# A change to a kernel

A Trainium2 kernel in raw Bass. Each change is traced through the code before it is run; then its result is given, and at the end why.

## The inputs

From the reference program:

~~~python
kernel_name = 'mk_prb_d1_jaxref_r4_63addc'
_drawn_inputs = setup_inputs
def setup_inputs(seed: int=0):
    np.random.seed(seed)
    _w = jnp.asarray
    def _L0_attn_setup():
        import jax, jax.numpy as jnp
        import numpy as np
        N_HEADS = 16
        ROPE_BASE = 10000.0
        def _rope(x):
            B, L, H, Dh = x.shape
            half = Dh // 2
            inv_freq = 1.0 / ROPE_BASE ** (jnp.arange(0, half, dtype=jnp.float32) / half)
            ang = jnp.arange(L, dtype=jnp.float32)[:, None] * inv_freq[None, :]
            cos = jnp.concatenate([jnp.cos(ang), jnp.cos(ang)], axis=-1).astype(x.dtype)
            sin = jnp.concatenate([jnp.sin(ang), jnp.sin(ang)], axis=-1).astype(x.dtype)
            cos = cos[None, :, None, :]
            sin = sin[None, :, None, :]
            x1, x2 = (x[..., :half], x[..., half:])
            rot = jnp.concatenate([-x2, x1], axis=-1)
            return x * cos + rot * sin
        key = jax.random.key(seed)
        k1, k2, k3 = jax.random.split(key, 3)
        B, L, D = (2, 512, 256)
        x = jax.random.normal(k1, (B, L, D), dtype=jnp.float32)
        w_qkv = jax.random.normal(k2, (3 * D, D), dtype=jnp.float32) * D ** (-0.5)
        w_out = jax.random.normal(k3, (D, D), dtype=jnp.float32) * D ** (-0.5)
        return {'x': x, 'w_qkv': w_qkv, 'w_out': w_out}
    _L0_attn_in = _L0_attn_setup()
    def _L0_ffn_setup():
        import jax, jax.numpy as jnp
        import numpy as np
        DIM = 256
        HIDDEN = 768
        SCALE = 1.0 / 127.0
        def _dequant(w_int, dtype):
            return w_int.astype(dtype) * jnp.asarray(SCALE, dtype)
        key = jax.random.key(seed)
        k_x, k_g, k_u, k_d = jax.random.split(key, 4)
        x = jax.random.normal(k_x, (4, 512, DIM), dtype=jnp.float32)
        w_gate = jax.random.randint(k_g, (HIDDEN, DIM), -127, 128, dtype=jnp.int32)
        w_up = jax.random.randint(k_u, (HIDDEN, DIM), -127, 128, dtype=jnp.int32)
        w_down = jax.random.randint(k_d, (DIM, HIDDEN), -127, 128, dtype=jnp.int32)
        return {'x': x, 'w_gate': w_gate, 'w_up': w_up, 'w_down': w_down}
    _L0_ffn_in = _L0_ffn_setup()
    _d = {'L0_attn_x': _L0_attn_in['x'], 'L0_attn_w_qkv': _L0_attn_in['w_qkv'], 'L0_attn_w_out': _L0_attn_in['w_out'], 'L0_ffn_w_gate': _L0_ffn_in['w_gate'], 'L0_ffn_w_up': _L0_ffn_in['w_up'], 'L0_ffn_w_down': _L0_ffn_in['w_down']}
    _x0 = _d['L0_attn_x']
    _d['L0_attn_x'] = jax.random.normal(jax.random.fold_in(jax.random.key(seed), 1), (4, 2048, 256), dtype=_x0.dtype)
    del _x0
    return _d
def setup_inputs(seed=0):
    import zlib
    import numpy as np
    out = dict(_drawn_inputs(seed))
    spreads = {}
    factors = {'L0_attn_w_qkv': 8.0, 'L0_attn_w_out': 8.0}
    for name, (base, spread) in spreads.items():
        noise = np.random.default_rng([zlib.crc32(name.encode()), seed]).standard_normal(out[name].shape)
        drawn = base * np.exp(spread * noise) if base else spread * noise
        out[name] = jnp.asarray(drawn.astype(out[name].dtype))
    for name, factor in factors.items():
        out[name] = (out[name] * factor).astype(out[name].dtype)
    return out
~~~

## The kernel

This version passes the check below. Parts that the changes do not touch are left out, as marked.

~~~python
import struct
from contextlib import ExitStack
import concourse.bass as bass
from concourse import mybir
F32 = mybir.dt.float32
BF16 = mybir.dt.bfloat16
F16 = mybir.dt.float16
I32 = mybir.dt.int32
ALU = mybir.AluOpType
ACT = mybir.ActivationFunctionType
AX = mybir.AxisListType
RMAX = bass.bass_isa.ReduceOp.max
P = 128
DH = 16
BANK = 512
TILES = 16
BLK = 4
PARTS = 2
Q_PART = [0, 1, 0]
K_PART = [0, 0, 1]
ROWS = len(Q_PART) * DH
HALF = 64
STAB_PARTS = 3
STAB_STEPS = 5
QK_LOADS = 2 * (2 + 2)
SLOTS = 4
LAG = 3
RING = 3
Y_BUFS = 8
UNROLL = SLOTS * TILES
PRODUCTS = [(0, 0), (0, 1), (1, 0)]
EXACT_PRODUCTS = [(0, 0), (1, 0)]
EPS = 1e-5
QUANT_SCALE = 1.0 / 127.0
X_SCALE = 2.0 ** 11
QK_SCALE = 2.0 ** 3
STAB_ONE = 2.0 ** 15
STAB_ONE_PAIR = struct.unpack("<f", struct.pack("<ee", STAB_ONE, STAB_ONE))[0]
W_SCALE = 2.0 ** 13
H_SCALE = 2.0 ** 10
EXACT_INT = 2.0 ** 11
EXPONENT = 0x7F800000
TWO_EXPONENTS = float(254 << 23)
def layer_program(nc, x, w_qkv, w_out, w_gate, w_up, w_down, cos_tab, sin_tab, ident_in, out, y_dram, qk_dram, inv_dram):
    TOKENS, D = x.shape
    HID = w_gate.shape[0]
    H = D // DH
    KT = D // P
    HT = HID // P
    NT = TOKENS // P
    NBLK = NT // BLK
    HEADS = (TOKENS // (TILES * P)) * H
    SCALE = float(DH) ** -0.5
# ... lines 54 to 58 left out
    def sb(stack, name, shape, dt=F32):
        return stack.enter_context(nc.sbuf_tensor(name, shape, dt))
    def sem(name):
        return keep.enter_context(nc.semaphore(name))
    PAIRS = BLK + HT
    PAIR_BANK = [6, 4, 2, 6, 4, 2, 6, 4, 2, 4]
    DOWN_BANK = [6, 7, 2, 3]
    H_BUFS = 4
    PREFIX = 3
    LN_STEPS = 5 + 3 * 4
    N_STAGED = 2 * KT
    ident = sb(keep, "ident", [P, P])
    identh = sb(keep, "identh", [P, P], F16)
    v_space = sb(keep, "v_space", [P, max(NT * D, (3 * D * D + D * D + 5 * HID * D + (3 * D + 2 * HID) * D) // P)])
    v_all = v_space[:, 0:NT * D].rearrange("p (t h d) -> p t h d", h=H, d=DH)
    woT = sb(keep, "woT", [P, KT, D])
    exp_scale = sb(keep, "exp_scale", [P, 2])
    q_op = sb(keep, "q_op", [P, SLOTS, TILES * P], F16)
    k_op = sb(keep, "k_op", [P, SLOTS, TILES * P], F16)
    v_op = sb(keep, "v_op", [P, 2, TILES, 32])
# ... lines 79 to 82 left out
    zero = sb(keep, "zero", [P, TILES])
    unit = sb(keep, "unit", [P, TILES])
    stab = sb(keep, "stab", [P, P // TILES, TILES], F16)
    stabT = sb(keep, "stabT", [STAB_PARTS * TILES, P], F16)
    sa = ExitStack()
# ... lines 88 to 93 left out
    NROW = 3 * D // P + 2 * HT
# ... lines 95 to 109 left out
    scale_m = sb(sa, "scale_m", [P, 3])
    fix_m = sb(sa, "fix_m", [P, 3])
    cos_t = sb(sa, "cos_t", [P, NT, DH // 2])
    sin_t = sb(sa, "sin_t", [P, NT, DH])
    x_ln = sb(sa, "x_ln", [P, BLK, D])
    x_res = sb(sa, "x_res", [P, BLK, D])
    stats = sb(sa, "stats", [P, BLK, 6])
    mv = sb(sa, "mv", [P, BLK, 2])
    ve = sb(sa, "ve", [P, BLK])
    seed = sb(sa, "seed", [P, BLK], I32)
    rs = sb(sa, "rs", [P, 4, BLK])
    nt_a = sb(sa, "nt_a", [P, 3, BLK])
    nt_b = sb(sa, "nt_b", [P, 3, BLK])
    xn = sb(sa, "xn", [P, BLK, D])
    xnT = sb(sa, "xnT", [P, 2, KT, BLK * P], F16)
    rot_c = sb(sa, "rot_c", [P, 2, 2 * D])
    rot_s = sb(sa, "rot_s", [P, 2, 2 * D])
    qk_rot = sb(sa, "qk_rot", [P, 2, 2 * D])
    parts = sb(sa, "parts", [P, BLK, PARTS, 2 * D], F16)
# ... lines 129 to 133 left out
    n0 = 0
# ... lines 135 to 140 left out
            nat[nm] = nat[nm].bitcast(I32)
        nat[nm] = nat[nm].rearrange("p (t c) -> p t c", c=cols)
        n0 += n
    n16 = NROW * D // 2
    nat16 = v_space[:, n0:n0 + 2 * n16].bitcast(F16).rearrange("p (a t c) -> p a t c", a=2, c=D)
    n0 += 2 * n16
    wdT32 = nat["dT"]
    sa.close()
    sB = ExitStack()
    probs = sb(sB, "probs", [P, 2, TILES * P])
    acc_sb = sb(sB, "acc_sb", [P, 2, BANK])
    sums = sb(sB, "sums", [P, TILES])
    inv_sum = sb(sB, "inv_sum", [P, TILES])
    inv_rows = sb(sB, "inv_rows", [P, BANK])
    oT_first = sb(sB, "oT_first", [P, KT, TILES * P])
    y_in = sb(sB, "y_in", [P, Y_BUFS, BLK, D])
    sB.close()
    def oT_of(n):
        if n == 0:
            return oT_first[:, :, :]
        return v_space[:, (n - 1) * TILES * D:n * TILES * D].rearrange("p (k n) -> p k n", k=KT)
    psum = keep.enter_context(nc.psum_tensor("psum", [P, 8 * BANK], F32))
    def bank(n, cols=BANK):
        return psum[:, n * BANK:n * BANK + cols]
    wqkv_loaded = sem("wqkv_loaded")
    wgate_loaded = sem("wgate_loaded")
    wup_loaded = sem("wup_loaded")
    wdown_loaded = sem("wdown_loaded")
# ... lines 169 to 176 left out
    lo_ready = sem("lo_ready")
    down_ready = sem("down_ready")
    lo_bits_ready = sem("lo_bits_ready")
    wd_full = sem("wd_full")
    wd_saved = sem("wd_saved")
    wt_full = sem("wt_full")
    wt_saved = sem("wt_saved")
    x_loaded = sem("x_loaded")
    xres_loaded = sem("xres_loaded")
    ln_step = sem("ln_step")
    xn_ready = sem("xn_ready")
    xT_full = sem("xT_full")
    xT_saved = sem("xT_saved")
    xlo_ready = sem("xlo_ready")
    pair_full = sem("pair_full")
    pair_used = sem("pair_used")
    silu_ready = sem("silu_ready")
    hhi_ready = sem("hhi_ready")
    hlo_ready = sem("hlo_ready")
    rope_ready = sem("rope_ready")
# ... lines 197 to 205 left out
    b_const = sem("b_const")
# ... lines 207 to 212 left out
    s2_used = sem("s2_used")
    pv_done = sem("pv_done")
# ... lines 215 to 226 left out
    res_ready = sem("res_ready")
    res_out = [sem(f"res_out{b}") for b in range(Y_BUFS)]
    wt_blocks = [(a, j, k) for a in range(2) for k in range(KT) for j in range(3 * D // P)]
    WGQ = len(wt_blocks) // 8
    wt_blocks += [(a, 3 * D // P + m * HT + j, k) for a in range(2) for m in range(2) for k in range(KT) for j in range(HT)]
    WG = len(wt_blocks) // 8
    N1 = HEADS * TILES
    FIRST2 = TILES + LAG
    STAB_AT = TILES + 1
    SAVE_AT = FIRST2 + TILES + 1
    INV_AT = SAVE_AT + 6
    STEPS_B = N1 + (INV_AT - TILES) + 1
    STAB_ITEMS = 2
    HEAD_ITEMS = 4 * TILES + STAB_ITEMS
    assert HEAD_ITEMS % RING == 0
    def head_of(g, at):
        h, r = divmod(g - at, TILES)
        return h if r == 0 and 0 <= h < HEADS else None
    def sequence_of(h):
        n = h >> (H.bit_length() - 1)
        if not isinstance(h, int):
            n.max_val = HEADS // H - 1
        return n
    def before(g, at):
        return min(max((g - at + TILES - 1) // TILES, 0), HEADS)
    def items_before(g):
        return 4 * min(max(g - FIRST2, 0), N1) + STAB_ITEMS * before(g, STAB_AT)
    def extra_items(g):
        return STAB_ITEMS * (head_of(g, STAB_AT) is not None)
    def run_steps(step):
        for c in range(STEPS_B):
            step(c, 0)
    WGF = WG - WGQ
    HI_FIRST = 7
    MAT_MAX_READY, H_INV_READY, SCALES_READY, DOWN_SPLIT, LO_MAX_READY = 5, 13, 20, 29, 31
    NQ = 3 * D // P
    NSPLIT = 2 + 2 * HT
    def split_unit(n):
        if n < 2:
            r0, r1 = ((0, 2 * D // P), (2 * D // P, NQ))[n]
            return nat["qkv"][:, r0:r1, :], scale_m[:, n:n + 1], slice(r0, r1)
        n -= 2
        return (nat["gi" if n < HT else "ui"][:, n % HT:n % HT + 1, :], scale_gu[:, n:n + 1],
                slice(NQ + n, NQ + n + 1))
    block = keep.enter_context(nc.Block())
    @block.sync
    def _(sp):
# ... lines 274 to 277 left out
        sp.dma_start(nat["ui"], w_up.rearrange("(t p) c -> p t c", p=P)).then_inc(wup_loaded, 16)
        sp.dma_start(nat["di"], w_down.rearrange("(t p) c -> p t c", p=P)).then_inc(wdown_loaded, 16)
        sp.dma_start(nat["o"], w_out.rearrange("(t p) c -> p t c", p=P)).then_inc(wout_loaded, 16)
        sp.dma_start(cos_t[:, :, :], cos_tab).then_inc(tables_loaded, 16)
        sp.dma_start(sin_t[:, :, :], sin_tab).then_inc(tables_loaded, 16)
        def load_x(k):
            sp.wait_ge(xn_ready, k)
            sp.dma_start(x_ln[:, :, :], x_blocks[k]).then_inc(x_loaded, 16)
        def block_a(k, left):
            if left >= 2:
                load_x(k + 2)
            sp.wait_ge(partsT_saved, BLK * (k + 1))
            for qg in range(2 * KT):
                dst = qk_dram[qg // KT, :, (qg % KT) * P:(qg % KT + 1) * P, bass.ds(k * (BLK * P), BLK * P)]
                sp.dma_start(dst.rearrange("a r n -> r a n"), staged[:, :, qg, :]).then_inc(staged_out, 16)
            sp.wait_ge(y_ready, BLK * (k + 1))
            sp.dma_start(y_blocks[k], y_blk[:, :, :]).then_inc(y_out, 16)
            if left >= 1:
                sp.dma_start(x_res[:, :, :], x_blocks[k + 1]).then_inc(xres_loaded, 16)
# ... lines 297 to 306 left out
        def load_piece(h, n):
            dst, src = head_pieces(h)[n]
            sp.dma_start(dst, src).then_inc(qk_loaded[h % SLOTS], 16)
        def load_head(h):
            for n in range(QK_LOADS):
                load_piece(h, n)
        sp.dma_start(x_res[:, :, :], x_blocks[0]).then_inc(xres_loaded, 16)
        load_x(1)
        block_a(0, 2)
        for k in range(1, NBLK - 2):
            block_a(k, 2)
            n = 2 * (k - (NBLK - 2 - QK_LOADS))
            if n == 0:
                sp.wait_ge(b_const, 2)
                sp.wait_ge(staged_out, 16 * N_STAGED * (TILES // BLK))
            if n >= 0:
                for m in (n, n + 1):
                    load_piece(m // QK_LOADS, m % QK_LOADS)
        block_a(NBLK - 2, 1)
        block_a(NBLK - 1, 0)
        sp.wait_ge(staged_out, 16 * N_STAGED * NBLK)
        sp.wait_ge(y_out, 16 * NBLK)
        sp.wait_ge(down_full, BLK * NBLK)
        def load_stab(hl, i):
            h = hl + SLOTS * i
            g = TILES * hl + STAB_AT
            sp.wait_ge(s2_used, items_before(g) + STAB_ITEMS + HEAD_ITEMS * SLOTS * i)
            for r in (0, HALF):
                dst = q_op[r + ROWS:r + ROWS + STAB_PARTS, hl % SLOTS, :].rearrange("a (t n) -> a t n", t=TILES)
                sp.dma_start(dst, stabT[:, :]).then_inc(stab_loaded, 16)
        def place_output(h):
# ... lines 338 to 345 left out
            for j in range(4):
                sp.dma_start(inv_rows[32 * j:32 * j + DH, :],
                             inv_dram[:, j * BANK:(j + 1) * BANK].to_broadcast([DH, BANK])).then_inc(inv_spread, 16)
            sp.wait_ge(o_ready, h + 1)
            row = m * DH % P
# ... lines 351 to 353 left out
        def load_y(k):
            b, r = k % Y_BUFS, k // Y_BUFS
            if r >= 1:
                sp.wait_ge(res_out[b], 16 * r)
            sp.dma_start(y_in[:, b], y_blocks[k]).then_inc(yin_loaded[b], 16)
        def store_out(k):
            sp.wait_ge(res_ready, 2 * (k + 1))
            sp.dma_start(out_blocks[k], y_in[:, k % Y_BUFS]).then_inc(res_out[k % Y_BUFS], 16)
# ... lines 362 to 371 left out
        STORED_EARLY = 4
# ... lines 373 to 384 left out
    def _(pe):
# ... lines 386 to 410 left out
        def turn_weights(grp, b):
            for j in range(8):
                a, r, c = wt_blocks[8 * grp + j]
                mm = pe.transpose(bank(b).bitcast(F16)[:, j * P:(j + 1) * P], nat16[:, a, r, c * P:(c + 1) * P], identh[:, :])
            mm.then_inc(wt_full, 1)
# ... lines 416 to 457 left out
        def block_a(k, last, ffn_products):
            if k > 0:
                for t in range(BLK):
                    qkv(k, t)
            for j in range(HT):
                a = take_pair(k, BLK + j)
                for w, dst in ((wgT, a), (wuT, a + 1)):
                    for c in range(KT):
                        for n, (xp, wp) in enumerate(ffn_products):
                            mm = pe.matmul(bank(dst), w[:, wp, c, j * P:(j + 1) * P], xnT[:, xp, c, :],
                                           start=(c == 0 and n == 0), stop=(c == KT - 1 and n == len(ffn_products) - 1))
                mm.then_inc(pair_full, 1)
                if 1 <= j <= BLK:
                    t = j - 1
                    pe.wait_ge(parts_ready, BLK * k + t + 1)
                    if t < 2:
                        pe.wait_ge(xT_saved, KT * (k + 1))
                        pe.wait_ge(xlo_ready, KT * (k + 1))
                    else:
                        pe.wait_ge(partsT_saved, BLK * k + t - 1)
                    turned = bank(t % 2).bitcast(F16)
                    for n in range(PARTS * 2 * KT):
                        a, qg = divmod(n, 2 * KT)
                        mm = pe.transpose(turned[:, n * P:(n + 1) * P], parts[:, t, a, qg * P:(qg + 1) * P], identh[:, :])
                    mm.then_inc(partsT_full, 1)
            if not last:
                turn_x(k + 1, False)
            def down(t, hidden):
                for j in hidden:
                    for n, (hp, wp) in enumerate(ffn_products):
                        mm = pe.matmul(bank(DOWN_BANK[t], D), hT[:, hp, j, t * P:(t + 1) * P], wdT[:, wp, j, :],
                                       start=(j == 0 and n == 0), stop=(j == HT - 1 and n == len(ffn_products) - 1))
                return mm
            for n in (HT - 2, HT - 1, HT):
                pe.wait_ge(hhi_ready, HT * k + n)
                pe.wait_ge(hlo_ready, HT * k + n)
                if n == HT - 1:
                    pe.wait_ge(pair_used, PAIRS * (k + 1) - 1)
                for t in range(PREFIX):
                    mm = down(t, range(HT - 2) if n == HT - 2 else [n - 1])
                    if n == HT:
                        mm.then_inc(down_full, 1)
            for t in range(PREFIX, BLK):
                down(t, range(HT)).then_inc(down_full, 1)
        def blocks_a(ffn_products):
            block_a(0, False, ffn_products)
            for k in range(1, NBLK - 1):
                block_a(k, False, ffn_products)
            block_a(NBLK - 1, True, ffn_products)
# ... lines 507 to 510 left out
        with pe.Else():
            blocks_a(PRODUCTS)
        pe.wait_ge(b_const, 6)
        pe.wait_ge(y_ready, BLK * NBLK)
        pe.wait_ge(partsT_saved, BLK * NBLK)
        def project(q):
            k, t = divmod(q, BLK)
            if q == 0:
                pe.wait_ge(s1_used, 2 * N1)
            if t == 0:
                pe.wait_ge(o_placed, 64 * H * (k // BLK + 1))
            if k >= 2 and t % 2 == 0:
                pe.wait_ge(res_ready, 2 * (k - 2) + t // 2 + 1)
            tok = k % BLK * BLK + t
            for c in range(KT):
                mm = pe.matmul(psum[:, 2 * (k % 2) * BANK + t * D:2 * (k % 2) * BANK + (t + 1) * D],
                               oT_of(k // BLK)[:, c, tok * P:(tok + 1) * P], woT[:, c, :], start=(c == 0), stop=(c == KT - 1))
            if t % 2 == 1:
                mm.then_inc(proj_full, 1)
        def max_half(c, i, half):
            hl, t = divmod(c, TILES)
            if t == 0 and half == 0:
                pe.wait_ge(qk_loaded[hl % SLOTS], 16 * QK_LOADS * (hl // SLOTS + 1 + i))
            n = 2 * c + half
            if n >= 2:
                pe.wait_ge(s1_used, n - 1 + 2 * UNROLL * i)
            s = hl % SLOTS
            for j in range(2):
                cols = (2 * half + j) * BANK
                r = HALF * j
                mm = pe.matmul(bank(2 * half + j), q_op[r:r + ROWS, s, t * P:(t + 1) * P], k_op[r:r + ROWS, s, cols:cols + BANK],
                               start=True, stop=True)
            mm.then_inc(s1_full, 1)
        def step(c, i):
            item = items_before(c)
            def take_bank(item):
                if item >= RING:
                    pe.wait_ge(s2_used, item - RING + 1 + HEAD_ITEMS * SLOTS * i)
                return 4 + item % RING
            if c < N1:
                max_half(c, i, 0)
            h = head_of(c, STAB_AT)
            if h is not None:
                pe.wait_ge(stab_step, STAB_STEPS * (h + 1 + SLOTS * i))
                b = take_bank(item)
                pe.transpose(bank(b).bitcast(F16)[:, 0:P], stab[:, :, :].rearrange("p a t -> p (a t)"),
                             identh[:, :]).then_inc(s2_full, STAB_ITEMS)
                item += STAB_ITEMS
            g2 = c - FIRST2
            def weigh_v(g3):
                if 0 <= g3 < N1:
                    h, t = divmod(g3, TILES)
                    if t == 0:
                        pe.wait_ge(v_ready, h + 1 + SLOTS * i)
                        if h >= 1:
                            pe.wait_ge(acc_saved, h + SLOTS * i)
                    pe.wait_ge(s2_used, items_before(c - 1) + extra_items(c - 1) + 4 + HEAD_ITEMS * SLOTS * i)
                    for j in range(4):
                        mm = pe.matmul(bank(7)[32 * j:32 * j + 32, :], v_op[:, h % 2, t, :], probs[:, g3 % 2, j * BANK:(j + 1) * BANK],
                                       start=(t == 0), stop=(t == TILES - 1), tile_position=(0, 32 * j))
                    mm.then_inc(pv_done, 1)
            for j in range(4):
                if j == 2 and c < N1:
                    max_half(c, i, 1)
                if j == 3:
                    weigh_v(g2 - 1)
                if 0 <= g2 < N1:
                    h, t = divmod(g2, TILES)
                    if t == 0 and j == 0:
                        pe.wait_ge(stab_loaded, 32 * (h + 1 + SLOTS * i))
                    b = take_bank(item)
                    r = HALF * (j % 2)
                    e = r + ROWS + STAB_PARTS
                    pe.matmul(bank(b), k_op[r:e, h % SLOTS, t * P:(t + 1) * P], q_op[r:e, h % SLOTS, j * BANK:(j + 1) * BANK],
                              start=True, stop=True).then_inc(s2_full, 1)
                    item += 1
            if c > N1:
                project(c - N1 - 1)
        run_steps(step)
        for q in range(STEPS_B - N1 - 1, NBLK * BLK):
            project(q)
    @block.scalar
    def _(act):
        def x_hi(k):
            for c in range(KT):
                act.wait_ge(xT_full, KT * k + c + 1)
                nc.scalar.activation(xnT[:, 0, c, :], bank(c), ACT.Copy, scale=X_SCALE).then_inc(xT_saved, 1)
        x_hi(0)
        act.wait_ge(wd_full, 1)
        nc.scalar.activation(woT[:, :, :].rearrange("p k e -> p (k e)"), bank(0), ACT.Copy).then_inc(wd_saved, 1)
        act.wait_ge(wd_full, 2)
        act.wait_ge(prep, H_INV_READY)
        for j in range(HT):
            nc.scalar.activation(wdT32[:, j, :], psum[:, BANK + j * D:BANK + (j + 1) * D], ACT.Copy,
                                 scale=h_inv[:, j:j + 1]).then_inc(wd_saved, 1)
        def split_hi(n):
            src, sc, rows = split_unit(n)
            nc.scalar.activation(nat16[:, 0, rows, :], src, ACT.Copy, scale=sc).then_inc(hi_ready, 1)
        wq_flat = wq16[:, :, :].rearrange("p a n -> p (a n)")
        wf_flat = wf16[:, :, :].rearrange("p a n -> p (a n)")
        def weights_out(grp):
            act.wait_ge(wt_full, grp + 1)
            dst, n, b = (wq_flat, grp, 4 + grp) if grp < WGQ else (wf_flat, grp - WGQ, (grp - WGQ) % 2)
            nc.scalar.activation(dst[:, n * 8 * P:(n + 1) * 8 * P], bank(b).bitcast(F16), ACT.Copy).then_inc(wt_saved, 1)
        act.wait_ge(prep, SCALES_READY)
        for n in range(2 + HI_FIRST):
            split_hi(n)
# ... lines 618 to 623 left out
        def h_hi(k, j):
            act.wait_ge(pair_used, PAIRS * k + BLK + j + 1)
            nc.scalar.activation(hT[:, 0, j, :], h32[:, j % H_BUFS, :], ACT.Copy).then_inc(hhi_ready, 1)
        def hi_part(k, t):
            act.wait_ge(qk_ready, BLK * k + t + 1)
            if not (isinstance(k, int) and k == 0):
                act.wait_ge(partsT_full, BLK * k)
            nc.scalar.activation(parts[:, t, 0, :], qk_rot[:, t % 2, :], ACT.Copy).then_inc(part_hi, 1)
        def block_a(k, last):
            def gate(j):
                act.wait_ge(pair_full, PAIRS * k + BLK + j + 1)
                nc.scalar.activation(silu[:, j % 2, :], bank(PAIR_BANK[BLK + j]), ACT.Silu,
                                     scale=gate_fix[:, j:j + 1]).then_inc(silu_ready, 1)
            def stage(t):
                if t == 0 and k > 0:
                    act.wait_ge(staged_out, 16 * N_STAGED * k)
                act.wait_ge(partsT_full, BLK * k + t + 1)
                nc.scalar.activation(staged[:, :, :, t * P:(t + 1) * P],
                                     bank(t % 2).bitcast(F16).rearrange("p (a q n) -> p a q n", a=PARTS, q=2 * KT),
                                     ACT.Copy).then_inc(partsT_saved, 1)
            hi_part(k, 0)
            hi_part(k, 1)
            gate(0)
            hi_part(k, 2)
            gate(1)
            stage(0)
            h_hi(k, 0)
            hi_part(k, 3)
            gate(2)
            stage(1)
            h_hi(k, 1)
            gate(3)
            stage(2)
            h_hi(k, 2)
            gate(4)
            stage(3)
            h_hi(k, 3)
            h_hi(k, 4)
            gate(5)
            h_hi(k, 5)
            if not last:
                x_hi(k + 1)
# ... lines 666 to 668 left out
        block_a(NBLK - 1, True)
        act.wait_ge(down_full, BLK * NBLK)
        act.wait_ge(y_ready, BLK * NBLK)
        act.wait_ge(y_out, 16 * NBLK)
        act.wait_ge(staged_out, 16 * N_STAGED * NBLK)
        act.wait_ge(prep, SCALES_READY)
        to_score = act.alloc_register("to_score")
        act.reg_load(to_score, exp_scale[0:1, 1:2].bitcast(I32))
        def step(c, i):
            item = items_before(c)
            def arrived(item, n=1):
                act.wait_ge(s2_full, item + n + HEAD_ITEMS * SLOTS * i)
                return 4 + item % RING
            h = head_of(c, SAVE_AT)
            if h is not None:
                act.wait_ge(pv_done, TILES * (h + 1 + SLOTS * i))
                if h >= 2:
                    act.wait_ge(o_placed, 64 * (h - 1 + SLOTS * i))
                nc.scalar.activation(acc_sb[:, h % 2, :], bank(7), ACT.Copy).then_inc(acc_saved, 1)
            h = head_of(c, STAB_AT)
            if h is not None:
                if h >= 1:
                    act.wait_ge(stab_loaded, 32 * (h + SLOTS * i))
                b = arrived(item, STAB_ITEMS)
                nc.scalar.activation(stabT[:, :], bank(b).bitcast(F16)[0:STAB_PARTS * TILES, 0:P], ACT.Copy).then_inc(s2_used, STAB_ITEMS)
                item += STAB_ITEMS
            g2 = c - FIRST2
            if 0 <= g2 < N1:
                if g2 >= 2:
                    act.wait_ge(pv_done, g2 - 1 + UNROLL * i)
                for j in range(4):
                    b = arrived(item)
                    nc.scalar.activation(probs[:, g2 % 2, j * BANK:(j + 1) * BANK], bank(b), ACT.Exp,
                                         scale=to_score).then_inc(s2_used, 1)
                    item += 1
        run_steps(step)
    @block.gpsimd
    def _(pool):
        pool.wait_ge(ident_loaded, 16)
        nc.gpsimd.tensor_copy(identh[:, :], ident[:, :]).then_inc(identh_ready, 1)
        k_words = k_op[:, :, :].rearrange("p s n -> p (s n)").bitcast(F32)
        pool.wait_ge(identh_ready, 1)
        nc.gpsimd.memset(k_words[32:HALF, :], STAB_ONE_PAIR).then_inc(b_const, 1)
        pool.wait_ge(b_const, 1)
        nc.gpsimd.memset(k_words[HALF + 32:P, :], STAB_ONE_PAIR).then_inc(b_const, 1)
        pool.wait_ge(wdown_loaded, 16)
        pool.wait_ge(b_const, 2)
        nc.gpsimd.tensor_copy(nat["d"], nat["di"]).then_inc(down_float, 1)
        pool.wait_ge(down_float, 1)
        nc.gpsimd.memset(v_op[:, :, :, DH:32], 1.0).then_inc(b_const, 1)
        pool.wait_ge(b_const, 3)
        nc.gpsimd.memset(stab[:, :, :], 0.0).then_inc(b_const, 1)
        pool.wait_ge(b_const, 4)
        nc.gpsimd.memset(zero[:, :], 0.0).then_inc(b_const, 1)
        pool.wait_ge(b_const, 5)
        nc.gpsimd.memset(unit[:, :], 1.0 / STAB_ONE).then_inc(b_const, 1)
        pool.wait_ge(b_const, 6)
        pool.wait_ge(prep, MAT_MAX_READY)
        pool.wait_ge(identh_ready, 1)
        pool.wait_ge(down_float, 1)
        nc.gpsimd.partition_all_reduce(mat_max[:, 1, :], mat_max[:, 0, :], P, RMAX).then_inc(mat_reduced, 1)
        pool.wait_ge(down_ready, 1)
        pool.wait_ge(mat_reduced, 1)
        nc.gpsimd.partition_all_reduce(down_max[:, 1, :], down_max[:, 0, :], P, RMAX).then_inc(mat_reduced, 1)
        pool.wait_ge(prep, LO_MAX_READY)
        pool.wait_ge(mat_reduced, 2)
        nc.gpsimd.partition_all_reduce(lo_max[:, 2, 0:1], lo_max[:, 1, 0:1], P, RMAX).then_inc(lo_bits_ready, 1)
        def qk_sum(k, t):
            pool.wait_ge(rope_ready, BLK * k + t + 1)
            if t >= 2 or not (isinstance(k, int) and k == 0):
                pool.wait_ge(parts_ready, BLK * k + t - 1)
            nc.gpsimd.tensor_tensor(qk_rot[:, t % 2, :], rot_c[:, t % 2, :], rot_s[:, t % 2, :],
                                    ALU.add).then_inc(qk_ready, 1)
        def lo_part(k, t):
            pool.wait_ge(part_hi, BLK * k + t + 1)
            nc.gpsimd.tensor_tensor(parts[:, t, 1, :], qk_rot[:, t % 2, :], parts[:, t, 0, :],
                                    ALU.subtract).then_inc(parts_ready, 1)
        def h_lo(k, j):
            pool.wait_ge(hhi_ready, HT * k + j + 1)
            nc.gpsimd.tensor_tensor(hT[:, 1, j, :], h32[:, j % H_BUFS, :], hT[:, 0, j, :], ALU.subtract).then_inc(hlo_ready, 1)
        def block_a(k):
            qk_sum(k, 0)
            qk_sum(k, 1)
            lo_part(k, 0)
            qk_sum(k, 2)
            lo_part(k, 1)
            qk_sum(k, 3)
            lo_part(k, 2)
            h_lo(k, 0)
            lo_part(k, 3)
            h_lo(k, 1)
            for j in range(2, HT - 1):
                h_lo(k, j)
        block_a(0)
        for k in range(1, NBLK):
            block_a(k)
        pool.wait_ge(down_full, BLK * NBLK)
        pool.wait_ge(y_ready, BLK * NBLK)
        pool.wait_ge(y_out, 16 * NBLK)
        pool.wait_ge(staged_out, 16 * N_STAGED * NBLK)
        nc.gpsimd.memset(inv_rows[:, :], 0.0).then_inc(rows_cleared, 1)
        def split_max(h, first):
            n = STAB_STEPS * h
            pool.wait_ge(max_ready, h + 1)
            nc.gpsimd.tensor_tensor(neg_unit[:, :], neg_max[:, :], unit[:, :], ALU.mult).then_inc(stab_step, 1)
            if not first:
                pool.wait_ge(stab_loaded, 32 * h)
            pool.wait_ge(stab_step, n + 1)
            nc.gpsimd.tensor_tensor(stab[:, 0, :], neg_unit[:, :], zero[:, :], ALU.add).then_inc(stab_step, 1)
            pool.wait_ge(stab_step, n + 2)
            nc.gpsimd.tensor_tensor(neg_rem[:, :], neg_unit[:, :], stab[:, 0, :], ALU.subtract).then_inc(stab_step, 1)
            pool.wait_ge(stab_step, n + 3)
            nc.gpsimd.tensor_tensor(stab[:, 1, :], neg_rem[:, :], zero[:, :], ALU.add).then_inc(stab_step, 1)
            pool.wait_ge(stab_step, n + 4)
            nc.gpsimd.tensor_tensor(stab[:, 2, :], neg_rem[:, :], stab[:, 1, :], ALU.subtract).then_inc(stab_step, 1)
        def copy_v(h):
            if h >= 2:
                pool.wait_ge(pv_done, TILES * (h - 1))
            n, m = divmod(h, H)
            src = v_all[:, n * TILES:(n + 1) * TILES, m:m + 1, :].rearrange("p t a d -> p t (a d)")
            nc.gpsimd.tensor_copy(v_op[:, h % 2, :, 0:DH], src).then_inc(v_ready, 1)
        def divide(h):
            u = h % 2
            pool.wait_ge(acc_saved, h + 1)
            pool.wait_ge(inv_spread, 64 * (h + 1))
            nc.gpsimd.tensor_tensor(acc_sb[:, u, :], acc_sb[:, u, :], inv_rows[:, :], ALU.mult).then_inc(o_ready, 1)
        for h in range(HEADS):
            copy_v(h)
            split_max(h, h == 0)
            if h >= 1:
                divide(h - 1)
        divide(HEADS - 1)
    @block.vector
    def _(dve):
        def row_stats(k):
            dve.wait_ge(x_loaded, 16 * (k + 1))
            for t in range(BLK):
                ins = nc.vector.bn_stats(stats[:, t, :], x_ln[:, t, :])
            ins.then_inc(ln_step, 1)
        def ln_steps(k, n):
            count = [LN_STEPS * k + n]
            def done(ins):
                count[0] = count[0] + 1
                ins.then_inc(ln_step, 1)
            def wait():
                dve.wait_ge(ln_step, count[0])
            return done, wait
        def ln_seed(k):
            done, wait = ln_steps(k, 1)
            wait()
            for t in range(BLK):
                ins = nc.vector.bn_aggr(mv[:, t, :], stats[:, t, :])
            done(ins)
            wait()
            done(nc.vector.tensor_scalar(ve[:, :], mv[:, :, 1], EPS, None, ALU.add))
            wait()
            done(nc.vector.tensor_scalar(seed[:, :], ve[:, :].bitcast(I32), 1, None, ALU.logical_shift_right))
            wait()
            done(nc.vector.tensor_scalar(rs[:, 0, :].bitcast(I32), seed[:, :], -1.0, float(0x5F3759DF), ALU.mult, ALU.add))
            wait()
        def ln_newton(k, r):
            done, wait = ln_steps(k, 5 + 4 * r)
            done(nc.vector.tensor_tensor(nt_a[:, r, :], rs[:, r, :], rs[:, r, :], ALU.mult))
            wait()
            done(nc.vector.tensor_tensor(nt_b[:, r, :], nt_a[:, r, :], ve[:, :], ALU.mult))
            wait()
            done(nc.vector.tensor_scalar(nt_a[:, r, :], nt_b[:, r, :], -0.5, 1.5, ALU.mult, ALU.add))
            wait()
            done(nc.vector.tensor_tensor(rs[:, r + 1, :], rs[:, r, :], nt_a[:, r, :], ALU.mult))
            wait()
        def normalise(k, first):
            if not first:
                dve.wait_ge(xT_full, KT * k)
            for t in range(BLK):
                ins = nc.vector.tensor_scalar(xn[:, t, :], x_ln[:, t, :], mv[:, t, 0:1], rs[:, 3, t:t + 1],
                                              ALU.subtract, ALU.mult)
            ins.then_inc(xn_ready, 1)
        def x_lo(k, c):
            dve.wait_ge(xT_saved, KT * k + c + 1)
            nc.vector.scalar_tensor_tensor(xnT[:, 1, c, :], bank(c), X_SCALE, xnT[:, 0, c, :], ALU.mult,
                                           ALU.subtract).then_inc(xlo_ready, 1)
        row_stats(0)
        ln_seed(0)
        for r in range(3):
            ln_newton(0, r)
        normalise(0, True)
        count = [0]
        def step_done(ins):
            count[0] += 1
            ins.then_inc(prep, 1)
        def wait_prep():
            dve.wait_ge(prep, count[0])
        def powers(dst_pow, dst_inv, src):
            step_done(nc.vector.tensor_scalar(dst_pow.bitcast(I32), src.bitcast(I32), EXPONENT, None, ALU.bitwise_and))
            wait_prep()
            step_done(nc.vector.tensor_scalar(dst_inv.bitcast(I32), dst_pow.bitcast(I32), -1.0, TWO_EXPONENTS, ALU.mult, ALU.add))
# ... lines 865 to 900 left out
        def split_lo(n):
            src, sc, rows = split_unit(n)
            dve.wait_ge(hi_ready, n + 1)
            nc.vector.scalar_tensor_tensor(nat16[:, 1, rows, :], src, sc, nat16[:, 0, rows, :], ALU.mult,
                                           ALU.subtract).then_inc(lo_ready, 1)
# ... lines 906 to 932 left out
        def rope(k, t):
            dve.wait_ge(pair_full, PAIRS * k + t + 1)
            if t >= 2 or not (isinstance(k, int) and k == 0):
                dve.wait_ge(qk_ready, BLK * k + t - 1)
            G = 2 * H
            a, b = PAIR_BANK[t], PAIR_BANK[t] + 1
            qk = bank(a).rearrange("p (g s f) -> p g s f", g=G, s=2)
            rc = rot_c[:, t % 2, :].rearrange("p (g s f) -> p g s f", g=G, s=2)
            rsn = rot_s[:, t % 2, :].rearrange("p (g s f) -> p g s f", g=G, s=2)
            tile = k * BLK + t
            HF = DH // 2
            cos = cos_t[:, bass.ds(tile, 1), :].rearrange("p a f -> p (a f)")
            sin = sin_t[:, bass.ds(tile, 1), :].rearrange("p a f -> p (a f)")
            for s in range(2):
                nc.vector.tensor_tensor(rc[:, :, s, :], qk[:, :, s, :], cos.unsqueeze(1).to_broadcast([P, G, HF]), ALU.mult)
            for s in range(2):
                ins = nc.vector.tensor_tensor(rsn[:, :, s, :], qk[:, :, 1 - s, :],
                                              sin[:, s * HF:(s + 1) * HF].unsqueeze(1).to_broadcast([P, G, HF]), ALU.mult)
            ins.then_inc(rope_ready, 1)
            nc.vector.tensor_scalar(v_all[:, bass.ds(tile, 1), :, :].rearrange("p a h d -> p (a h d)"), bank(b, D), fix_m[:, 1:2],
                                    None, ALU.mult).then_inc(pair_used, 1)
        def gate_up(k, j):
            dve.wait_ge(silu_ready, HT * k + j + 1)
            dve.wait_ge(pair_full, PAIRS * k + BLK + j + 1)
            if j >= H_BUFS:
                dve.wait_ge(hlo_ready, HT * k + j - H_BUFS + 1)
            elif not (isinstance(k, int) and k == 0):
                dve.wait_ge(hlo_ready, HT * k)
            nc.vector.scalar_tensor_tensor(h32[:, j % H_BUFS, :], bank(PAIR_BANK[BLK + j] + 1), h_fix[:, j:j + 1], silu[:, j % 2, :],
                                           ALU.mult, ALU.mult).then_inc(pair_used, 1)
        def add_x(k, t):
            dve.wait_ge(down_full, BLK * k + t + 1)
            if t == 0:
                dve.wait_ge(xres_loaded, 16 * (k + 1))
                if not (isinstance(k, int) and k == 0):
                    dve.wait_ge(y_out, 16 * k)
            nc.vector.scalar_tensor_tensor(y_blk[:, t, :], bank(DOWN_BANK[t], D), fix_m[:, 2:3], x_res[:, t, :], ALU.mult,
                                           ALU.add).then_inc(y_ready, 1)
        def block_a(k, left):
            for t in range(BLK):
                rope(k, t)
            if k == 0:
                dve.wait_ge(wt_saved, WG)
            gate_up(k, 0)
            if k == 0:
                row_stats(1)
            gate_up(k, 1)
            if left >= 1:
                ln_seed(k + 1)
                ln_newton(k + 1, 0)
            gate_up(k, 2)
            if left >= 1:
                ln_newton(k + 1, 1)
                ln_newton(k + 1, 2)
            gate_up(k, 3)
            if left >= 1:
                normalise(k + 1, False)
            gate_up(k, 4)
            gate_up(k, HT - 1)
            dve.wait_ge(hhi_ready, HT * (k + 1))
            dve.wait_ge(hlo_ready, HT * (k + 1) - 1)
            nc.vector.tensor_tensor(hT[:, 1, HT - 1, :], h32[:, (HT - 1) % H_BUFS, :], hT[:, 0, HT - 1, :],
                                    ALU.subtract).then_inc(hlo_ready, 1)
            if left >= 1:
                for c in range(KT):
                    x_lo(k + 1, c)
            if left >= 2:
                row_stats(k + 2)
            for t in range(BLK):
                add_x(k, t)
        block_a(0, 2)
        for k in range(1, NBLK - 2):
            block_a(k, 2)
        block_a(NBLK - 2, 1)
        block_a(NBLK - 1, 0)
        dve.wait_ge(b_const, 6)
        def add_y(half):
            k, u = divmod(half, 2)
            b = k % Y_BUFS
            if u == 0:
                dve.wait_ge(yin_loaded[b], 16 * (k // Y_BUFS + 1))
            dve.wait_ge(proj_full, half + 1)
            nc.vector.tensor_tensor(y_in[:, b, 2 * u:2 * u + 2, :], bank(2 * (k % 2) + u).rearrange("p (t d) -> p t d", t=2),
                                    y_in[:, b, 2 * u:2 * u + 2, :], ALU.add).then_inc(res_ready, 1)
        def step(c, i):
            hl, t = divmod(c, TILES)
            h = head_of(c, TILES)
            if h is not None:
                dve.wait_ge(s1_used, 2 * TILES * (h + 1 + SLOTS * i))
                if h >= 1:
                    dve.wait_ge(stab_step, STAB_STEPS * (h + SLOTS * i))
                nc.vector.tensor_reduce(neg_max[:, :], row_max[:, h % 2, :, :], AX.X, ALU.max, negate=True).then_inc(max_ready, 1)
            h = head_of(c, INV_AT)
            if h is not None:
                dve.wait_ge(sums_moved, 64 * (h + 1 + SLOTS * i))
                if h >= 1:
                    dve.wait_ge(inv_stored, 16 * (h + SLOTS * i))
                nc.vector.reciprocal(inv_sum[:, :], sums[:, :]).then_inc(sum_inv, 1)
            if c < N1:
                for half in range(2):
                    dve.wait_ge(s1_full, 2 * c + half + 1 + 2 * UNROLL * i)
                    nc.vector.tensor_reduce(row_max[:, hl % 2, t, half:half + 1], psum[:, 2 * half * BANK:(2 * half + 2) * BANK],
                                            AX.X, ALU.max).then_inc(s1_used, 1)
# ... lines 1036 to 1041 left out
def kernel(**inputs):
# ... lines 1043 to 1052 left out
    unit = np.float32(QK_SCALE / (X_SCALE * W_SCALE))
    cos, sin = cos * unit, sin * unit
    cos = np.tile(cos, (nb, 1)).reshape(n_tok // P, P, half).transpose(1, 0, 2)
    sin = np.tile(np.concatenate([-sin, sin], axis=1), (nb, 1)).reshape(n_tok // P, P, DH).transpose(1, 0, 2)
# ... lines 1057 to 1068 left out
    ins = [nc.dram_tensor(n, a.shape, mybir.dt.from_np(a.dtype), kind="ExternalInput").ap() for n, a in arrays.items()]
    out = nc.dram_tensor("out_y", (n_tok, D), F32, kind="ExternalOutput").ap()
    y_dram = nc.dram_tensor("y_dram", (n_tok, D), F32, kind="Internal").ap()
    qk_dram = nc.dram_tensor("qk_dram", (2, PARTS, D, n_tok), F16, kind="Internal").ap()
    inv_dram = nc.dram_tensor("inv_dram", (1, L), F32, kind="Internal").ap()
# ... lines 1074 to 1077 left out
~~~

## The check

Each version is built for the chip and then run in the instruction-level simulator with its race detector on. The run must end, and the outputs must be finite and agree with the reference within bounds. A version can fail by a data race, a semaphore race, a deadlock, NaN or inf, wrong values, a read of memory that it has not written, or a refusal by the build. The simulator fills memory that was never written with NaN and refuses most reads of bytes that still belong to an earlier tile.

## Change 1, to the kernel above

~~~diff
--- before.py
+++ after.py
@@ -27,6 +27,8 @@
 LAG = 3
 RING = 3
 Y_BUFS = 8
+PV_LAG = 2
+PROBS = PV_LAG + 1
 UNROLL = SLOTS * TILES
 PRODUCTS = [(0, 0), (0, 1), (1, 0)]
 EXACT_PRODUCTS = [(0, 0), (1, 0)]
@@ -65,7 +67,7 @@
     DOWN_BANK = [6, 7, 2, 3]
     H_BUFS = 4
     PREFIX = 3
-    LN_STEPS = 5 + 3 * 4
+    LN_STEPS = 3 + 3 * 4 - 1
     N_STAGED = 2 * KT
     ident = sb(keep, "ident", [P, P])
     identh = sb(keep, "identh", [P, P], F16)
@@ -147,7 +149,7 @@
     wdT32 = nat["dT"]
     sa.close()
     sB = ExitStack()
-    probs = sb(sB, "probs", [P, 2, TILES * P])
+    probs = sb(sB, "probs", [P, PROBS, TILES * P])
     acc_sb = sb(sB, "acc_sb", [P, 2, BANK])
     sums = sb(sB, "sums", [P, TILES])
     inv_sum = sb(sB, "inv_sum", [P, TILES])
@@ -183,7 +185,10 @@
     wt_saved = sem("wt_saved")
     x_loaded = sem("x_loaded")
     xres_loaded = sem("xres_loaded")
+    ln_stats = sem("ln_stats")
+    ln_var = sem("ln_var")
     ln_step = sem("ln_step")
+    ln_ready = sem("ln_ready")
     xn_ready = sem("xn_ready")
     xT_full = sem("xT_full")
     xT_saved = sem("xT_saved")
@@ -233,7 +238,7 @@
     N1 = HEADS * TILES
     FIRST2 = TILES + LAG
     STAB_AT = TILES + 1
-    SAVE_AT = FIRST2 + TILES + 1
+    SAVE_AT = FIRST2 + TILES + PV_LAG
     INV_AT = SAVE_AT + 6
     STEPS_B = N1 + (INV_AT - TILES) + 1
     STAB_ITEMS = 2
@@ -317,7 +322,7 @@
             block_a(k, 2)
             n = 2 * (k - (NBLK - 2 - QK_LOADS))
             if n == 0:
-                sp.wait_ge(b_const, 2)
+                sp.wait_ge(b_const, 6)
                 sp.wait_ge(staged_out, 16 * N_STAGED * (TILES // BLK))
             if n >= 0:
                 for m in (n, n + 1):
@@ -557,23 +562,30 @@
                              identh[:, :]).then_inc(s2_full, STAB_ITEMS)
                 item += STAB_ITEMS
             g2 = c - FIRST2
-            def weigh_v(g3):
+            def weigh_v(part):
+                g3 = g2 - PV_LAG
                 if 0 <= g3 < N1:
                     h, t = divmod(g3, TILES)
+                    if t == 0 and part == 0:
+                        return
                     if t == 0:
                         pe.wait_ge(v_ready, h + 1 + SLOTS * i)
                         if h >= 1:
                             pe.wait_ge(acc_saved, h + SLOTS * i)
-                    pe.wait_ge(s2_used, items_before(c - 1) + extra_items(c - 1) + 4 + HEAD_ITEMS * SLOTS * i)
+                    if t == 0 or part == 0:
+                        pe.wait_ge(s2_used, items_before(c - PV_LAG + 1) + HEAD_ITEMS * SLOTS * i)
+                    n0, n1 = (0, BANK) if t == 0 else (part * (BANK // 2), (part + 1) * (BANK // 2))
                     for j in range(4):
-                        mm = pe.matmul(bank(7)[32 * j:32 * j + 32, :], v_op[:, h % 2, t, :], probs[:, g3 % 2, j * BANK:(j + 1) * BANK],
-                                       start=(t == 0), stop=(t == TILES - 1), tile_position=(0, 32 * j))
-                    mm.then_inc(pv_done, 1)
+                        mm = pe.matmul(bank(7)[32 * j:32 * j + 32, n0:n1], v_op[:, h % 2, t, :],
+                                       probs[:, g3 % PROBS, j * BANK + n0:j * BANK + n1],
+                                       start=(t == 0), stop=(t == TILES - 1 and part == 1), tile_position=(0, 32 * j))
+                    if part == 1:
+                        mm.then_inc(pv_done, 1)
             for j in range(4):
-                if j == 2 and c < N1:
-                    max_half(c, i, 1)
-                if j == 3:
-                    weigh_v(g2 - 1)
+                if j == 2:
+                    weigh_v(0)
+                    if c < N1:
+                        max_half(c, i, 1)
                 if 0 <= g2 < N1:
                     h, t = divmod(g2, TILES)
                     if t == 0 and j == 0:
@@ -584,6 +596,7 @@
                     pe.matmul(bank(b), k_op[r:e, h % SLOTS, t * P:(t + 1) * P], q_op[r:e, h % SLOTS, j * BANK:(j + 1) * BANK],
                               start=True, stop=True).then_inc(s2_full, 1)
                     item += 1
+            weigh_v(1)
             if c > N1:
                 project(c - N1 - 1)
         run_steps(step)
@@ -694,11 +707,11 @@
                 item += STAB_ITEMS
             g2 = c - FIRST2
             if 0 <= g2 < N1:
-                if g2 >= 2:
-                    act.wait_ge(pv_done, g2 - 1 + UNROLL * i)
+                if g2 >= PROBS:
+                    act.wait_ge(pv_done, g2 - PROBS + 1 + UNROLL * i)
                 for j in range(4):
                     b = arrived(item)
-                    nc.scalar.activation(probs[:, g2 % 2, j * BANK:(j + 1) * BANK], bank(b), ACT.Exp,
+                    nc.scalar.activation(probs[:, g2 % PROBS, j * BANK:(j + 1) * BANK], bank(b), ACT.Exp,
                                          scale=to_score).then_inc(s2_used, 1)
                     item += 1
         run_steps(step)
@@ -709,19 +722,48 @@
         k_words = k_op[:, :, :].rearrange("p s n -> p (s n)").bitcast(F32)
         pool.wait_ge(identh_ready, 1)
         nc.gpsimd.memset(k_words[32:HALF, :], STAB_ONE_PAIR).then_inc(b_const, 1)
+        def ln_scale(k):
+            count = [LN_STEPS * k]
+            def done(ins):
+                count[0] = count[0] + 1
+                ins.then_inc(ln_step, 1)
+            def wait():
+                pool.wait_ge(ln_step, count[0])
+            pool.wait_ge(ln_var, k + 1)
+            if k >= 1:
+                pool.wait_ge(xn_ready, k)
+            done(nc.gpsimd.tensor_scalar(ve[:, :], mv[:, :, 1], EPS, None, ALU.add))
+            wait()
+            done(nc.gpsimd.tensor_scalar(seed[:, :], ve[:, :].bitcast(I32), 1, None, ALU.logical_shift_right))
+            wait()
+            done(nc.gpsimd.tensor_scalar(rs[:, 0, :].bitcast(I32), seed[:, :], -1.0, float(0x5F3759DF), ALU.mult, ALU.add))
+            wait()
+            for r in range(3):
+                done(nc.gpsimd.tensor_tensor(nt_a[:, r, :], rs[:, r, :], rs[:, r, :], ALU.mult))
+                wait()
+                done(nc.gpsimd.tensor_tensor(nt_b[:, r, :], nt_a[:, r, :], ve[:, :], ALU.mult))
+                wait()
+                done(nc.gpsimd.tensor_scalar(nt_a[:, r, :], nt_b[:, r, :], -0.5, 1.5, ALU.mult, ALU.add))
+                wait()
+                last = nc.gpsimd.tensor_tensor(rs[:, r + 1, :], rs[:, r, :], nt_a[:, r, :], ALU.mult)
+                if r < 2:
+                    done(last)
+                    wait()
+            last.then_inc(ln_ready, 1)
+        ln_scale(0)
+        pool.wait_ge(wdown_loaded, 16)
         pool.wait_ge(b_const, 1)
-        nc.gpsimd.memset(k_words[HALF + 32:P, :], STAB_ONE_PAIR).then_inc(b_const, 1)
-        pool.wait_ge(wdown_loaded, 16)
-        pool.wait_ge(b_const, 2)
         nc.gpsimd.tensor_copy(nat["d"], nat["di"]).then_inc(down_float, 1)
         pool.wait_ge(down_float, 1)
         nc.gpsimd.memset(v_op[:, :, :, DH:32], 1.0).then_inc(b_const, 1)
+        pool.wait_ge(b_const, 2)
+        nc.gpsimd.memset(stab[:, :, :], 0.0).then_inc(b_const, 1)
         pool.wait_ge(b_const, 3)
-        nc.gpsimd.memset(stab[:, :, :], 0.0).then_inc(b_const, 1)
+        nc.gpsimd.memset(zero[:, :], 0.0).then_inc(b_const, 1)
         pool.wait_ge(b_const, 4)
-        nc.gpsimd.memset(zero[:, :], 0.0).then_inc(b_const, 1)
+        nc.gpsimd.memset(unit[:, :], 1.0 / STAB_ONE).then_inc(b_const, 1)
         pool.wait_ge(b_const, 5)
-        nc.gpsimd.memset(unit[:, :], 1.0 / STAB_ONE).then_inc(b_const, 1)
+        nc.gpsimd.memset(k_words[HALF + 32:P, :], STAB_ONE_PAIR).then_inc(b_const, 1)
         pool.wait_ge(b_const, 6)
         pool.wait_ge(prep, MAT_MAX_READY)
         pool.wait_ge(identh_ready, 1)
@@ -759,8 +801,10 @@
             h_lo(k, 1)
             for j in range(2, HT - 1):
                 h_lo(k, j)
-        block_a(0)
-        for k in range(1, NBLK):
+            if k + 2 < NBLK:
+                ln_scale(k + 2)
+        ln_scale(1)
+        for k in range(NBLK):
             block_a(k)
         pool.wait_ge(down_full, BLK * NBLK)
         pool.wait_ge(y_ready, BLK * NBLK)
@@ -804,39 +848,16 @@
             dve.wait_ge(x_loaded, 16 * (k + 1))
             for t in range(BLK):
                 ins = nc.vector.bn_stats(stats[:, t, :], x_ln[:, t, :])
-            ins.then_inc(ln_step, 1)
-        def ln_steps(k, n):
-            count = [LN_STEPS * k + n]
-            def done(ins):
-                count[0] = count[0] + 1
-                ins.then_inc(ln_step, 1)
-            def wait():
-                dve.wait_ge(ln_step, count[0])
-            return done, wait
-        def ln_seed(k):
-            done, wait = ln_steps(k, 1)
-            wait()
+            ins.then_inc(ln_stats, 1)
+        def ln_mean(k):
+            dve.wait_ge(ln_stats, k + 1)
+            if k >= 1:
+                dve.wait_ge(ln_ready, k)
             for t in range(BLK):
                 ins = nc.vector.bn_aggr(mv[:, t, :], stats[:, t, :])
-            done(ins)
-            wait()
-            done(nc.vector.tensor_scalar(ve[:, :], mv[:, :, 1], EPS, None, ALU.add))
-            wait()
-            done(nc.vector.tensor_scalar(seed[:, :], ve[:, :].bitcast(I32), 1, None, ALU.logical_shift_right))
-            wait()
-            done(nc.vector.tensor_scalar(rs[:, 0, :].bitcast(I32), seed[:, :], -1.0, float(0x5F3759DF), ALU.mult, ALU.add))
-            wait()
-        def ln_newton(k, r):
-            done, wait = ln_steps(k, 5 + 4 * r)
-            done(nc.vector.tensor_tensor(nt_a[:, r, :], rs[:, r, :], rs[:, r, :], ALU.mult))
-            wait()
-            done(nc.vector.tensor_tensor(nt_b[:, r, :], nt_a[:, r, :], ve[:, :], ALU.mult))
-            wait()
-            done(nc.vector.tensor_scalar(nt_a[:, r, :], nt_b[:, r, :], -0.5, 1.5, ALU.mult, ALU.add))
-            wait()
-            done(nc.vector.tensor_tensor(rs[:, r + 1, :], rs[:, r, :], nt_a[:, r, :], ALU.mult))
-            wait()
+            ins.then_inc(ln_var, 1)
         def normalise(k, first):
+            dve.wait_ge(ln_ready, k + 1)
             if not first:
                 dve.wait_ge(xT_full, KT * k)
             for t in range(BLK):
@@ -848,9 +869,7 @@
             nc.vector.scalar_tensor_tensor(xnT[:, 1, c, :], bank(c), X_SCALE, xnT[:, 0, c, :], ALU.mult,
                                            ALU.subtract).then_inc(xlo_ready, 1)
         row_stats(0)
-        ln_seed(0)
-        for r in range(3):
-            ln_newton(0, r)
+        ln_mean(0)
         normalise(0, True)
         count = [0]
         def step_done(ins):
@@ -969,21 +988,16 @@
             nc.vector.scalar_tensor_tensor(y_blk[:, t, :], bank(DOWN_BANK[t], D), fix_m[:, 2:3], x_res[:, t, :], ALU.mult,
                                            ALU.add).then_inc(y_ready, 1)
         def block_a(k, left):
+            if k == 0:
+                row_stats(1)
+                ln_mean(1)
             for t in range(BLK):
                 rope(k, t)
             if k == 0:
                 dve.wait_ge(wt_saved, WG)
             gate_up(k, 0)
-            if k == 0:
-                row_stats(1)
             gate_up(k, 1)
-            if left >= 1:
-                ln_seed(k + 1)
-                ln_newton(k + 1, 0)
             gate_up(k, 2)
-            if left >= 1:
-                ln_newton(k + 1, 1)
-                ln_newton(k + 1, 2)
             gate_up(k, 3)
             if left >= 1:
                 normalise(k + 1, False)
@@ -998,6 +1012,7 @@
                     x_lo(k + 1, c)
             if left >= 2:
                 row_stats(k + 2)
+                ln_mean(k + 2)
             for t in range(BLK):
                 add_x(k, t)
         block_a(0, 2)
~~~

### Trace

1. The diff, hunk by hunk.
 - Constants: `PV_LAG = 2`, `PROBS = 3`.
 - `LN_STEPS` goes from 17 to 3+12-1 = 14.
 - `probs` grows from 2 to 3 slots, 8 KiB more per partition.
 - New semaphores: `ln_stats`, `ln_var`, `ln_ready`.
 - `SAVE_AT` becomes FIRST2+TILES+2, and `INV_AT` and `STEPS_B` follow.
 - sync: `b_const` wait 2 becomes 6.
 - tensor: `weigh_v` is split into two column halves of bank 7, lagging two tiles.
 - scalar: three `probs` slots and a new `pv_done` wait.
 - gpsimd: the rsqrt chain moves here as `ln_scale`; the constant memsets are reordered.
 - vector: `ln_seed` and `ln_newton` are removed, `ln_mean` is added, `row_stats(1)` moves ahead of rope.

2. LN step counts. `ln_scale` calls `done` for three seed operations, four in r=0, four in r=1 and three in r=2: 14, equal to `LN_STEPS`. The last operation increments `ln_ready` instead. Call k starts at 14k, and every `wait()` follows exactly one `done`, so each threshold is exact. All `ln_step` increments now come from gpsimd in a chain.

3. Is the chain closed between calls? `ln_scale(1)` writes `ve` while the last operation of call 0 could still run on other cores. That operation reads `rs[2]`, `nt_a[2]` and writes `rs[3]`. Call 1 first waits `ln_var >= 2`, and `ln_mean(1)` waits `ln_ready >= 1`, which is that last operation. It also waits `xn_ready >= 1`, so `normalise(0)` has finished reading `rs[3]`. This holds for every k.

4. `mv` hazards. `ln_mean(k)` overwrites `mv`, whose readers are `ln_scale(k-1)` (column 1) and `normalise(k-1)` (column 0). The first is covered by `ln_ready >= k`, which completes after the first operation of that chain. The second reads on vector, the same engine, earlier in program order: `normalise(0)` precedes `ln_mean(1)`; `normalise(k+1)` precedes `ln_mean(k+2)` in `block_a(k)`. `row_stats(k)` waits `x_loaded`, and `load_x(k)` waits `xn_ready >= k`, which is `normalise(k-1)` complete. `ln_mean(k)` then waits `ln_stats >= k+1`. Closed by a semaphore chain. `stats` is rewritten by `row_stats(k)` after `bn_aggr(k-1)`; `xn_ready >= k` implies `ln_ready >= k`, implying `ln_var >= k`. Closed.

5. Does `normalise` see `mv` and `rs`? It waits `ln_ready >= k+1`, which follows `ln_var >= k+1`. Its removed `ln_step` waits are thereby replaced. Can `ln_var` be met by an increment on the last of four `bn_aggr` only? Vector finishes in order, and the old code used the same single increment.

6. Deadlock in phase A. Vector: `row_stats(0)`, `ln_mean(0)`, `normalise(0)` waiting `ln_ready >= 1`. gpsimd: identh copy needs `ident_loaded`; first memset; `ln_scale(0)` needs `ln_var >= 1`. No cycle. Then gpsimd waits `wdown_loaded`, a sync DMA with no visible dependence on vector.
 Vector prep, partly unseen, needs `down_float` and `mat_reduced`, both produced before `ln_scale(1)`. Gpsimd's last prep action waits `prep >= 31`, all earlier than vector's `block_a`.
 `ln_scale(1)` needs `ln_var >= 2`, from the start of vector `block_a(0)`. That needs `x_loaded >= 32`; sync issues `load_x(1)` before `block_a(0)`, waiting `xn_ready >= 1`. Good. Gpsimd then enters `block_a(0)`, whose `qk_sum(0,0)` needs `rope_ready >= 1`, after `ln_mean(1)` on vector.

7. Middle trip k=1. `ln_scale(k+2)` sits at the end of gpsimd `block_a(k)`; it needs `ln_var >= k+3`, from vector `ln_mean(k+2)` after `x_lo(k+1)`. Vector there first waits `hlo_ready >= HT*(k+1)-1`, which gpsimd's `h_lo(k, HT-2)` gives before `ln_scale`. `x_lo` needs `xT_saved`, `x_hi(k+1)` on scalar, after turn_x, which needs `xn_ready >= k+2`, already issued. `row_stats(k+2)` needs `load_x(k+2)`, issued by sync at the start of `block_a(k)` after `xn_ready >= k+2`. Could sync be stuck earlier at `y_ready` of block k-1? That comes from `add_x(k-1)`, before vector's block k. `add_x(k)` is after `ln_mean(k+2)`, but does not feed it. Last: k+2 = NBLK-1 in `block_a(NBLK-3)`, vector left=2 there. Counts match: 16 calls each side with NT=64, NBLK=16.

8. Sync wait `b_const >= 6` occurs at k = 16-2-8 = 6, and gpsimd reaches 6 in prep. The `k_words[HALF+32:P]` memset is now sixth, so `b_const >= 6` orders it before the loads. Are the memsets exact? b_const: first 1, v_op 2, stab 3, zero 4, unit 5, k_words 6. Each waits its predecessor: v_op follows `down_float` and `b_const >= 1`. Other `b_const` readers printed wait 6.
 Does memset on partitions 96:128 overlap anything early? `k_op` is in `keep`, untouched until the loads.

9. Operands on gpsimd: SBUF tensor_scalar with `ALU.add`, `mult`, and `logical_shift_right` on I32. The seed formula multiplies an int32 by -1 and adds 0x5F3759DF in fp32, as vector did. Is a logical shift on gpsimd legal? The Trainium skill does not list its ALU operations; for this engine it says that ordinary elementwise arithmetic runs there in fp32. The shift by 1 on bits near 0x3F800000 needs raw bits; whether the build takes it on Pool is unprinted. If it is taken with an fp32 path, a seed would be rounded in about seven low bits, which three Newton steps absorb.

10. Space. `probs` adds 8 KiB to sB. From sB: probs 24576, acc_sb 4096, sums 64, inv_sum 64, inv_rows 2048, oT_first 2*2048*4 = 16384, y_in 8*4*256*4 = 32768: 80000 bytes. keep: v_space NT*D*4 = 65536 or the staging: 3*65536+65536+5*768*256+(768+1536)*256 = 1835008 elements, /128 = 14336, *4 = 57344, so 65536. Plus ident 512, identh 256, woT 2048, q_op 16384, k_op 16384, v_op 4096: about 105 KiB with small ones. Total near 186 KB against about 208 KiB; unseen lines 79–82 add `row_max` and similar. It fits unless they are large.
 sB overlays sa: does larger sB shift aliasing of early-phase loads? Phase B's `y_in` writes follow sync's waits for the end of phase A, `down_full`, `y_ready`, `staged_out`. `probs` writes follow scalar's waits on `down_full`, `y_ready`, `y_out`, `staged_out`, and `inv_rows` likewise.

11. `weigh_v` by hand. At c, g3 = g2-2. For t=0, part 0 returns; part 1 does all columns 0:512 with start, so a bank's bits clear once per quadrant. For t≥1, two halves with start false accumulate on disjoint columns. stop only matters at part 1. `pv_done` fires once per tile.
 The wait: `items_before(c-1)` = 4*(c-1-FIRST2) + stab items with STAB_AT+TILES·h < c-1. Tile g3 = c-FIRST2-2 is processed in scalar step c-2, and items before c-1 include it wholly. Correct. For part 1 with t≥1 it inherits the part 0 wait.

12. Deadlock of this wait: PE at step c between j=1 and j=2 needs scalar done through step c-2. Those s2_full were issued at PE step c-2. Scalar at step c-2 writes slot (g2)%3 needing `pv_done >= g2-2` with g2=c-2-FIRST2, i.e. tile c-FIRST2-5 done. PE issued tile c-1-FIRST2-2 at step c-1. Fine.
 Slot reuse: tile g2 overwrites tile g2-3, and `pv_done >= g2-2` means g2-2 tiles, 0..g2-3, done. Exact.

13. `acc_saved` at t=0: tile 16h issued at c = 16h+FIRST2+2, end of the step. Scalar saves head h-1 at c = SAVE_AT+16(h-1) = FIRST2+2+16h, at the start of that step. It waits `pv_done >= 16h`; the last tile 16h-1 issues at PE step FIRST2+16h+1. PE at the same step c must issue its four s2 matmuls through `take_bank`, ring 3, before `weigh_v(1)`: j=3 needs item-2 used, that is scalar's item j=0 of the same step, which follows the save; the save's `pv_done` wait needs only tiles up to step c-1. No cycle. The stab item is at 16h+17, while FIRST2+2 = 21, so no collision: 21 mod 16 = 5, STAB 1.

14. `v_op` reuse: `copy_v(h)` waits `pv_done >= 16(h-1)`, head h-2 finished. Good. `stabT`, `q_op` unaffected.
 INV_AT = 19+16+2+6 = 43. In vector step, sums_moved comes from sync's unseen place_output after acc_saved; offsets keep six steps. STEPS_B = N1+28. PE `project` begins c>N1; projections use banks 0–3 and wait `o_placed >= 64*H*...`. With q=0 at c=N1+1: head 0..15 of sequence 0, placed long before. Tokens 64, in-loop q from 0 to 26 wait for sequence k//4 = up to 1, not the last heads: 4 sequences of 16 tiles; q=26 is k=6, n=1. Last weigh_v at c = N1+FIRST2+1 = N1+20 < N1+28. Project at c precedes nothing it needs. Fine; `oT_of(1)` overlays v_all of sequence 0 only.

15. Vector's `add_y` in hidden step lines may follow `proj_full`; STEPS_B-derived counts are shared. SAVE_AT and INV_AT are symbolic there, so the unseen lines probably follow, though this cannot be confirmed.

16. Weighing. Every traced semaphore count closes. The riskiest new accesses are the `mv`/`rs` hand-offs, closed by `ln_ready >= k` and `pool.wait_ge(xn_ready, k)`, and the `probs` rewrite, closed by `pv_done >= g2 - PROBS + 1`. The remaining doubt is the gpsimd shift operand and the hidden lines. The forecast is a pass.

Verdict before the run: it passes the check (chance of passing: 73 in 100).

### Result

The version was refused by the build.

~~~text
AssertionError: tensor_scalar on nc.gpsimd: op0=logical_shift_right and op1=bypass must each be one of bypass, add, subtract, mult, max, min, is_equal, is_gt, is_ge, is_le, is_lt, the Pool engine's TENSOR_SCALAR op set (neuron-cc: NCC_IXCG966 "Instruction engine check failed (Pool)"; a bit-vector op pair is a Vector-engine-only form there, NCC_IBIR766). not_equal and the bit-vector ops run on nc.vector.tensor_scalar; divide, pow, mod and abs_max on neither engine's tensor_scalar
  line 1089, in kernel: layer_program(nc, *ins, out, y_dram, qk_dram, inv_dram)
  line 718, in layer_program: @block.gpsimd
  line 753, in _: ln_scale(0)
  line 737, in ln_scale: done(nc.gpsimd.tensor_scalar(seed[:, :], ve[:, :].bitcast(I32), 1, None, ALU.logical_shift_right))
~~~

## Why change 1 failed

Another version passed the same check. Against the failing version:

~~~diff
--- before.py
+++ after.py
@@ -67,7 +67,7 @@
     DOWN_BANK = [6, 7, 2, 3]
     H_BUFS = 4
     PREFIX = 3
-    LN_STEPS = 3 + 3 * 4 - 1
+    LN_STEPS = 2 + 3 * 4 - 1
     N_STAGED = 2 * KT
     ident = sb(keep, "ident", [P, P])
     identh = sb(keep, "identh", [P, P], F16)
@@ -118,7 +118,6 @@
     stats = sb(sa, "stats", [P, BLK, 6])
     mv = sb(sa, "mv", [P, BLK, 2])
     ve = sb(sa, "ve", [P, BLK])
-    seed = sb(sa, "seed", [P, BLK], I32)
     rs = sb(sa, "rs", [P, 4, BLK])
     nt_a = sb(sa, "nt_a", [P, 3, BLK])
     nt_b = sb(sa, "nt_b", [P, 3, BLK])
@@ -734,9 +733,7 @@
                 pool.wait_ge(xn_ready, k)
             done(nc.gpsimd.tensor_scalar(ve[:, :], mv[:, :, 1], EPS, None, ALU.add))
             wait()
-            done(nc.gpsimd.tensor_scalar(seed[:, :], ve[:, :].bitcast(I32), 1, None, ALU.logical_shift_right))
-            wait()
-            done(nc.gpsimd.tensor_scalar(rs[:, 0, :].bitcast(I32), seed[:, :], -1.0, float(0x5F3759DF), ALU.mult, ALU.add))
+            done(nc.gpsimd.tensor_scalar(rs[:, 0, :].bitcast(I32), ve[:, :].bitcast(I32), -0.5, float(0x5F3759DF), ALU.mult, ALU.add))
             wait()
             for r in range(3):
                 done(nc.gpsimd.tensor_tensor(nt_a[:, r, :], rs[:, r, :], rs[:, r, :], ALU.mult))
@@ -750,6 +747,7 @@
                     done(last)
                     wait()
             last.then_inc(ln_ready, 1)
+        pool.wait_ge(b_const, 1)
         ln_scale(0)
         pool.wait_ge(wdown_loaded, 16)
         pool.wait_ge(b_const, 1)
~~~

The change moves the rsqrt chain from the Vector engine to Pool, and one moved line carries an operation that Pool's tensor_scalar does not have: `nc.gpsimd.tensor_scalar(seed[:, :], ve[:, :].bitcast(I32), 1, None, ALU.logical_shift_right)`. The builder reaches it in `ln_scale(0)`, checks op0 against the Pool TENSOR_SCALAR op set (bypass, add, subtract, mult, max, min and five comparisons), and asserts. The rule comes from the message. The preceding `ALU.add` line is in the set, so the shift is the first line refused.

In the passing kernel the same shift stood as `nc.vector.tensor_scalar(seed[:, :], ...)`; the message says bit-vector ops run there.

The repair cures it. Hunk 3 drops the shift and `seed`, and folds the halving into the multiply: `ve[:, :].bitcast(I32), -0.5, float(0x5F3759DF), ALU.mult, ALU.add`, both ops in the set. Hunk 1 follows with one step fewer: 2 + 12 - 1 = 13 `done` calls (2 + 4 + 4 + 3). Hunk 2 removes the unused buffer. Hunk 4 adds `pool.wait_ge(b_const, 1)` ahead of `ln_scale(0)`; the refusal does not depend on it.

On a chip. The build refuses this version, so no program exists and nothing reaches a chip.

The trace in hindsight. Step 9 went wrong. It asked "Is a logical shift on gpsimd legal?", answered that "The Trainium skill does not list its ALU operations", and moved on to the effect of rounding; step 16 then forecast a pass with the shift as "remaining doubt". A new op on a new engine was thus left open while the verdict treated it as legal. The printed code gave a hint, not the list: every shift or `bitwise_and` in the printed part of the passing kernel stands on `nc.vector`, while its Pool tensor arithmetic uses only add, subtract and mult. The op list itself is the builder's rule.

Step 7's "16 calls each side" holds: k = 0 and 1 directly, and k + 2 for k = 0 to 13. Step 3 says the last operation "reads `rs[2]`, `nt_a[2]` and writes `rs[3]`", which matches. Step 2's 14 is right for the failing version. Step 13's "j=3 needs item-2 used" holds as a count: `take_bank` waits for `s2_used` to reach `item - RING + 1`, which is item - 2, and the j=0 item of the same step is the last one that this count takes in.

To carry over. When a change moves instructions from the Vector engine to Pool, check each ALU op of every moved tensor_scalar against Pool's set in the message: shifts and other bit-vector ops are not in it. An op whose legality stays open should lower the forecast, not be passed over.
